# A change to a kernel

A Trainium2 kernel in raw Bass. Each change is traced through the code before it is run; then its result is given, and at the end why.

## The inputs

From the reference program:

~~~python
kernel_name = 'mk_xattn_ffn_d1_seqx_r4_8d4906'
~~~

The reference program's inputs, by name, type and shape:

~~~text
x: float32 [4, 1024, 256]
ctx_1024: float32 [4, 154, 256]
L0_xattn_Wk: float32 [256, 256]
L0_xattn_Wv: float32 [256, 256]
L0_xattn_bv: float32 [256]
L0_xattn_Wq: float32 [256, 256]
L0_xattn_bq: float32 [256]
L0_xattn_Wo: float32 [256, 256]
L0_xattn_bo: float32 [256]
L0_ffn_shared_w1: float32 [1024, 256]
L0_ffn_shared_w2: float32 [256, 1024]
L0_ffn_experts_w1: float32 [8, 1024, 256]
L0_ffn_experts_w2: float32 [8, 256, 1024]
L0_ffn_gate_w: float32 [8, 256]
~~~

## The kernel

This version passes the check below. Parts that the changes do not touch are left out, as marked.

~~~python
from contextlib import ExitStack
import concourse.bass as bass
from concourse import mybir
F32 = mybir.dt.float32
F16 = mybir.dt.float16
BF16 = mybir.dt.bfloat16
I32 = mybir.dt.int32
U32 = mybir.dt.uint32
ALU = mybir.AluOpType
ACT = mybir.ActivationFunctionType
AX = mybir.AxisListType
SUM = bass.bass_isa.ReduceOp.add
P = 128
def xattn_moe_kernel(nc, x, ctx_in, Wk, Wv, bv, Wq, bq, Wo, bo, sw1, sw2, ew1, ew2, gate_w, out):
    B, S, D = x.shape
    C = ctx_in.shape[1]
    E, HID, _ = ew1.shape
    KD = D // P
    KH = HID // P
    C2 = C - P
    NT = B * S // P
    JT = S // P
    R = 2 * P
    SHARED = B * S // R
    ROUTED = (2 * B * S + E * (R - 1)) // R
    SH1 = 9
    SH2 = SHARED - SH1
    NF = SHARED + ROUTED
    HALVES = 2 * ROUTED
    BANKS = HID * R // P // 512
    CB = KH // BANKS
    NS = E + 1
    SLOT = 4 * KD * HID
    EPS = 1e-5
    ROW_SCALE_LOG = 11
    ROW_SCALE = float(1 << ROW_SCALE_LOG)
    NEG_SCALE = -float(D) ** -0.5
# ... lines 38 to 43 stand in the diff
    sb_list = ExitStack()
    with sb_list as es:
        def sb(name, shape, dt):
# ... lines 47 to 49 left out
        rows_dram = nc.dram_tensor("ln_rows", [NT * P, 2 * D], F16, kind="Internal").ap()
# ... lines 51 to 54 left out
        work = sb("work", [P, 5120], F32)
# ... lines 56 to 79 left out
        tab = sb("tab", [P, 3, NF], F32)
        woff = sb("woff", [P, NF], I32)
        tok = sb("tok", [P, HALVES], U32)
        idx = sb("idx", [P, 2], U32)
        slot_u = sb("slot_u", [P, 2, NT], U32)
        gates = sb("gates", [P, 2, NT], F32)
        wflat = wts[:, :, :].rearrange("p s n -> p (s n)")
        NSL = NS - 1
        att = wts[:, NSL, :].bitcast(F32)
# ... lines 89 to 111 left out
        xn = work[:, 0:512].rearrange("p (u d) -> p u d", u=2)
        xnT = work[:, 512:1024].rearrange("p (u k t) -> p u k t", u=2, k=2)
        sc = work[:, 1024:1024 + 2 * C].rearrange("p (u c) -> p u c", u=2)
# ... lines 115 to 121 stand in the diff
                    t[:, 1024:2048].bitcast(F16).rearrange("p (u d) -> p u d", u=4))
        ln_beside = ln_buffers(work[:, 1920:3968])
# ... lines 124 to 132 stand in the diff
        def by_token(t):
            return t.rearrange("p (i e) -> p i e", e=E)
# ... lines 135 to 137 left out
        m1, m2, sel1, sel2, ex, den = (nt32[:, i, :] for i in range(6))
# ... lines 139 to 143 left out
        RC = 16
        CHUNKS = 2 * NT // RC
# ... lines 146 to 150 left out
        tkf = rout[:, 1280:1280 + 2 * HALVES]
# ... lines 152 to 157 left out
        ps = [es.enter_context(nc.psum_tensor(f"bank{i}", [P, 512], F32)) for i in range(8)]
# ... lines 159 to 163 left out
        pY, pT16 = ps[4], ps[5][:, :].bitcast(F16).rearrange("p (s k t) -> p s k t", s=2, k=2)
        pPre, pTot, pTok = ps[6], ps[7], ps[6]
        names = """x0 x1 x2 x3 w_in c_in b_in const_ready ones_ready u_ready bv_bc u_bc su_pe su_ev values_ready dchain
# ... lines 167 to 173 stand in the diff
        raw_in = [sm["raw_in0"], sm["raw_in1"]]
        rows_st = [sm[f"rows{i}"] for i in range(4)]
        grow_in = [sm[f"grow_in{i}"] for i in range(4)]
        block = es.enter_context(nc.Block())
        def alone(eng):
            eng.sem_inc(sm["passed"], 1)
# ... lines 180 to 185 stand in the diff
        def w1_part(slot_off, s, k, lo, n):
            at = slot_off + (s * KD + k) * HID + lo
            return wflat[:, bass.ds(at, n)]
        def w2_part(slot_off, s, c):
            at = slot_off + 2 * KD * HID + (s * KH + c) * D
            return wflat[:, bass.ds(at, D)]
        def tile_pairs(eng, lo, hi, body):
            if lo % 2 and lo < hi:
                body(lo, 1)
                lo += 1
            pairs = (hi - lo) // 2
            if pairs > 1:
                with eng.Fori(lo // 2, lo // 2 + pairs) as t:
                    body(2 * t, 0)
                    body(2 * t + 1, 1)
                lo += 2 * pairs
            while lo < hi:
                body(lo, lo % 2)
                lo += 1
        @block.sync
        def _(sp):
# ... lines 207 to 219 left out
            def load_w1(t, src):
                if not isinstance(t, int) or t > 0:
                    sp.wait_ge(sm["wt_ps"], 8 * t - 4)
                sp.dma_start(raws[0].rearrange("p (c d) -> p c d", c=KH), src).then_inc(raw_in[0], 16)
            def load_w2(t, src):
                if not isinstance(t, int) or t > 0:
                    sp.wait_ge(sm["wt_ps"], 8 * t)
                sp.dma_start(raws[1].rearrange("p (a h) -> p a h", a=KD), src).then_inc(raw_in[1], 16)
            load_w1(0, sw1.rearrange("(c p) d -> p c d", p=P))
            load_w2(0, sw2.rearrange("(a p) h -> p a h", p=P))
            def load_expert_w1(t):
                load_w1(t, ew1[bass.ds(t - 1, 1)].rearrange("a (c p) d -> p (a c) d", p=P))
            def load_expert_w2(t):
                load_w2(t, ew2[bass.ds(t - 1, 1)].rearrange("a (q p) h -> p (a q) h", p=P))
            def store_rows(z, w, zrow):
                sp.wait_ge(sm["z_lo"], AHEAD + z + 1)
# ... lines 236 to 252 stand in the diff
                sp.wait_ge(sm["y_done"], j + SH1 + 1)
                sp.dma_start(y_dram[bass.ds(j * R, R), :].rearrange("(h p) d -> p h d", p=P),
                             ybuf.rearrange("p (h d) -> p h d", h=2)).then_inc(sm["y_store"], 16)
            tile_pairs(sp, 0, ROUTED, store_y)
            for i in range(0, NT, 2):
                sp.wait_ge(sm["comb_done"], i + 2)
                if i // 2 >= SH1:
                    sp.wait_ge(sm["y_done"], ROUTED + i // 2 + 1)
# ... lines 261 to 263 left out
            sp.wait_ge(sm["out_st"], 16 * NT // 2)
        @block.gpsimd
        def _(pool):
            n = [0]
            def link(ins):
                n[0] += 1
                ins.then_inc(sm["pchain"], 1)
                pool.wait_ge(sm["pchain"], n[0])
# ... lines 272 to 290 left out
            def across(t, m):
                pool.wait_ge(sm["raw_sq"], 4 * t + 2 * m + 2)
                if not isinstance(t, int) or t > 0:
                    pool.wait_ge(sm["scale_ready"], 2 * t + m - 1)
                alone(pool)
                pool.partition_all_reduce(asq[:, m, :], psq[:, m, :], P, SUM)\
                    .then_inc(sm["all_sq"], 1)
            def low(z, w):
                pool.wait_ge(sm["z_hi"], z + 1)
                zf, _, zrow = ln_beside
# ... lines 301 to 314 stand in the diff
                pool.wait_ge(sm["xg_t"], tau)
                alone(pool)
                pool.dma_start(xg[:, :, :], rows_dram[bass.ds(i * R, R), :].rearrange("(h p) d -> p h d", p=P))\
                    .then_inc(sm["rows_in"], 32)
            def rows_by_slot(j, u):
                pool.wait_ge(sm["xg_t"], j + SH1)
                alone(pool)
                pool.tensor_copy(idx[:, :], tok[:, bass.ds(2 * j, 2)]).then_inc(sm["idx_ready"], 1)
                pool.wait_ge(sm["idx_ready"], j + 1)
                alone(pool)
                for h in range(2):
# ... lines 326 to 337 stand in the diff
                if i >= 4:
                    pool.wait_ge(sm["comb_done"], i - 3)
# ... lines 340 to 356 left out
        def _(pe):
# ... lines 358 to 360 left out
            def bank_read(step):
                batch, part = divmod(step - 9, 3)
# ... lines 363 to 460 left out
            def values(i, u, b):
                pe.wait_ge(sm["ptt_done"], 2 * i + 2)
                if not isinstance(i, int) or i > 0:
                    pe.wait_ge(sm["x2_done"], i)
                pe.matmul(pPV[:, 0:D], pT[:, u, 0, :], vct[:, bass.ds(b, 1), 0, :].rearrange("p a d -> p (a d)"),
                          start=True, stop=False)
                pe.matmul(pPV[:, 0:D], pT[0:C2, u, 1, :],
                          vct[0:C2, bass.ds(b, 1), 1, :].rearrange("p a d -> p (a d)"),
                          start=False, stop=True).then_inc(sm["pv_ps"], 1)
            def weight_bank(t, g):
# ... lines 471 to 476 left out
                for r in range(4):
                    if m == 0:
                        k, c = g // 2, (g % 2) * 4 + r
                        src = raws[0][:, c * D + k * P:c * D + (k + 1) * P]
                    else:
                        c, a = 2 * (g - 4) + r // 2, r % 2
                        src = raws[1][:, a * HID + c * P:a * HID + (c + 1) * P]
# ... lines 484 to 486 left out
            def step(i, t, s, b1, b3, beside=lambda place: None):
# ... lines 488 to 502 left out
            def transpose_z(z, w, bufs):
                pe.wait_ge(sm["z_done"], z + 1)
                for k in range(KD):
                    last = pe.transpose(pZT[:, k * P:(k + 1) * P],
                                        bufs[0][:, w % 2, k * P:(k + 1) * P], identf[:, :])
                last.then_inc(sm["zt_ps"], 1)
            def logits(z, w, bufs):
                pe.wait_ge(sm["ztt_done"], AHEAD + z + 1)
                for k in range(KD):
                    last = pe.matmul(pLG[:, bass.ds(z * E, E)], bufs[1][:, w % 2, k, :], gateT[:, k, :],
                                     start=(k == 0), stop=(k == 1))
# ... lines 514 to 537 stand in the diff
                    pe.wait_ge(sm["xt_done"], tau)
                if isinstance(tau, int) and tau == 1:
                    pe.wait_ge(sm["wlo"], 8 * NS)
                for h in range(2):
                    for s in range(2):
                        for k in range(KD):
                            last = pe.transpose(pT16[:, s, k, h * P:(h + 1) * P],
                                                xg[:, h, s * D + k * P:s * D + (k + 1) * P], ident16[:, :])
                last.then_inc(sm["xg_t"], 1)
            def up(tau, u, g, off):
                n = BANKS * tau + g
                if g == 0:
                    pe.wait_ge(sm["xt_done"], tau + 1)
                if not isinstance(tau, int) or tau > 0:
                    pe.wait_ge(sm["silu_done"], n - BANKS + 1)
                for r in range(CB):
                    c = g * CB + r
                    first = True
# ... lines 556 to 562 stand in the diff
                pe.wait_ge(sm["lo_done"], BANKS * tau + g + 1)
                if g == 0 and (not isinstance(tau, int) or tau > 0):
                    pe.wait_ge(sm["y_done"], tau)
                for r in range(CB):
                    c = g * CB + r
                    for sw, sh in ((0, 0), (0, 1), (1, 0)):
                        for h in range(2):
                            first = g == 0 and r == 0 and sw == 0 and sh == 0
                            last = pe.matmul(
                                pY[:, h * D:(h + 1) * D],
                                hring[:, g, sh, r * R + h * P:r * R + (h + 1) * P],
                                w2_part(off, sw, c), start=first and h == 0,
                                stop=(g == BANKS - 1 and r == CB - 1 and sw == 1), skip_group_check=True)
                last.then_inc(sm["y_ps"], 1)
            def offset(tau):
# ... lines 578 to 590 stand in the diff
                    down(tau - 1, 3, old)
                if more:
# ... lines 593 to 599 left out
            def fixed(tau):
# ... lines 601 to 607 left out
            def invert(c):
                pe.wait_ge(sm["oneh_ready"], c + 1)
                for q in range(RC):
                    for h in range(2):
                        last = pe.matmul(pTok[:, h * HALVES:(h + 1) * HALVES], oh_pos[:, q, :],
                                         oh_row[h][:, q, :], start=(c == 0 and q == 0 and h == 0),
                                         stop=(c == CHUNKS - 1 and q == RC - 1), skip_group_check=True)
                last.then_inc(sm["tok_ps"], 1)
# ... lines 616 to 629 stand in the diff
                        logits(z - 1, (z - 1) % 4, ln_last)
                    if z < NT:
                        transpose_z(z, z % 4, ln_last)
            ffn(0, 0, fixed, None, beside=lambda g: beside_first(0, g))
            for tau in range(1, SH1):
# ... lines 635 to 645 stand in the diff
            tile_pairs(pe, tau + 1, NF - 1, lambda tau, u: ffn(tau, u, fixed, fixed))
            ffn(NF - 1, (NF - 1) % 2, fixed, fixed, more=False)
# ... lines 648 to 650 left out
        def _(act):
            def take(step):
                act.wait_ge(sm["su_pe"], step + 1)
# ... lines 654 to 692 left out
            def weight_high(t, g):
                m, q = g // 4, pW[g]
                if g % 4 == 0:
                    act.wait_ge(sm["scale_ready"], 2 * t + m + 1)
                act.wait_ge(sm["wt_ps"], 8 * t + g + 1)
                alone(act)
                at = t * SLOT + (m * 2 * KD * HID) + (g % 4) * 512
                act.activation(wflat[:, bass.ds(at, 512)], q[:, :], ACT.Copy,
                               scale=wscale[:, m, bass.ds(t, 1)]).then_inc(sm["whi"], 1)
            def raw_squares(t, m, h):
                n = 4 * t + 2 * m + h
                act.wait_ge(raw_in[m], 16 * t + 16)
                if not isinstance(t, int) or t > 0:
                    act.wait_ge(sm["all_sq"], 2 * t + m - 1)
                if not isinstance(t, int) or n > 0:
                    act.wait_ge(sm["raw_sq"], n)
                act.activation(squares, raws[m][:, h * 1024:(h + 1) * 1024], ACT.Square,
                               accum_out=psq[:, m, h:h + 1]).then_inc(sm["raw_sq"], 1)
            def high(z, w, bufs):
                act.wait_ge(sm["z_done"], z + 1)
                act.wait_ge(rows_st[w % 4], 4 * (AHEAD + z - w % 4))
                act.activation(bufs[2][:, w % 4, 0:D], bufs[0][:, w % 2, :], ACT.Copy).then_inc(sm["z_hi"], 1)
            def z_to_sbuf(z, w, bufs):
                act.wait_ge(sm["zt_ps"], AHEAD + z + 1)
                act.wait_ge(sm["lg_ps"], AHEAD + z - 1)
                act.activation(bufs[1][:, w % 2, :, :].rearrange("p k t -> p (k t)"), pZT, ACT.Copy)\
                    .then_inc(sm["ztt_done"], 1)
            def att(i, b, j):
# ... lines 721 to 759 stand in the diff
                    n = BANKS * tau + g
                    act.wait_ge(sm["h_ps"], n + 1)
                    if not isinstance(tau, int) or n >= 2:
                        act.wait_ge(sm["lo_done"], n - 1)
                    alone(act)
                    act.activation(sring[:, g % 2, :], pH[g][:, :], ACT.Silu,
                                   scale=tab[:, 0, bass.ds(tau, 1)]).then_inc(sm["silu_done"], 1)
                    act.wait_ge(sm["silu_done"], n + 1)
# ... lines 768 to 770 left out
                    act.activation(hring[:, g, 0, :], sring[:, g % 2, :], ACT.Copy,
                                   scale=tab[:, 1, bass.ds(tau, 1)]).then_inc(sm["hi_done"], 1)
# ... lines 773 to 791 stand in the diff
        @block.vector
        def _(dve):
            n = [0]
            def link(ins):
# ... lines 796 to 819 stand in the diff
            dve.wait_ge(sm["ones_ready"], 1)
            dve.wait_ge(sm["b_in"], 64)
            link(dve.tensor_scalar(bvbc[:, 0, :], ones_f, bv_c[:, 0:1], None, ALU.mult))
            dve.tensor_scalar(bvbc[:, 1, :], ones_f, bv_c[:, 1:2], None, ALU.mult).then_inc(sm["bv_bc"], 1)
            for i in range(NT):
                if i % JT == 0:
                    dve.wait_ge(sm[f"x{i // JT}"], 16)
                last = dve.bn_stats(stats[:, i, :], xres[:, i, :])
            link(last)
# ... lines 829 to 835 stand in the diff
                dve.wait_ge(sm["su_ev"], 9)
                link(dve.tensor_tensor(vct[:, b, 0, :], q[:, 0:D], cbs, ALU.add))
                dve.tensor_tensor(vct[0:C2, b, 1, :], q[0:C2, D:2 * D], cbs[0:C2, :], ALU.add)\
                    .then_inc(sm["values_ready"], 1)
            def scale(t, m):
# ... lines 841 to 854 left out
            def weight_low(t, g):
                m, q = g // 4, pW[g]
                at = t * SLOT + (m * 2 * KD * HID) + (g % 4) * 512
                dve.wait_ge(sm["whi"], 8 * t + g + 1)
                dve.scalar_tensor_tensor(out=wflat[:, bass.ds(at + KD * HID, 512)], in0=q[:, :],
                                         scalar=wscale[:, m, bass.ds(t, 1)], in1=wflat[:, bass.ds(at, 512)],
                                         op0=ALU.mult, op1=ALU.subtract).then_inc(sm["wlo"], 1)
# ... lines 862 to 878 left out
            def add_attention(i, u):
                dve.wait_ge(sm["rinv_done"], i + 1)
                dve.wait_ge(sm["pv_ps"], i + 1)
                dve.scalar_tensor_tensor(out=row(i), in0=pPV[:, 0:D], scalar=rinv[:, u:u + 1], in1=row(i),
                                         op0=ALU.mult, op1=ALU.add).then_inc(sm["x2_done"], 1)
            def statistics(i):
                dve.wait_ge(sm["x2_done"], i + 1)
                alone(dve)
                dve.bn_stats(stats[:, bass.ds(i, 1), :].rearrange("p a s -> p (a s)"), row(i))\
# ... lines 888 to 894 stand in the diff
                dve.wait_ge(sm["z_lo"], AHEAD + z - 1)
                dve.tensor_scalar(bufs[0][:, w % 2, :], row(z), mean[:, bass.ds(z, 1)], rstd[:, bass.ds(z, 1)],
                                  ALU.subtract, ALU.mult).then_inc(sm["z_done"], 1)
            def low(z, w, bufs):
# ... lines 899 to 956 stand in the diff
            link(dve.tensor_scalar(hsc[:, :], wscale[:, 0, :], 2.0 ** -8, None, ALU.mult))
            link(dve.tensor_tensor(inv2[:, :], hsc[:, :], wscale[:, 1, :], ALU.mult))
            link(dve.tensor_scalar(inv2[:, :].bitcast(I32), inv2[:, :].bitcast(I32), -1.0, ONE2,
# ... lines 960 to 970 stand in the diff
                dve.scalar_tensor_tensor(out=hring[:, g, 1, :], in0=sring[:, g % 2, :],
                                         scalar=tab[:, 1, bass.ds(tau, 1)], in1=hring[:, g, 0, :],
                                         op0=ALU.mult, op1=ALU.subtract).then_inc(sm["lo_done"], 1)
            def add_shared(i, tau):
                dve.wait_ge(sm["y_ps"], BANKS * tau + BANKS)
                two = xres[:, bass.ds(2 * i, 2), :].rearrange("p a d -> p (a d)")
                dve.scalar_tensor_tensor(out=two, in0=pY[:, :], scalar=inv2[:, 0:1], in1=two,
                                         op0=ALU.mult, op1=ALU.add).then_inc(sm["y_done"], 1)
# ... lines 979 to 982 left out
            def expert_rows(tau):
                dve.wait_ge(sm["y_ps"], BANKS * tau + BANKS)
                if not isinstance(tau, int) or tau > SH1:
                    dve.wait_ge(sm["y_store"], 16 * (tau - SH1))
                dve.tensor_scalar(ybuf, pY[:, :], tab[:, 2, bass.ds(tau, 1)], None, ALU.mult)\
                    .then_inc(sm["y_done"], 1)
# ... lines 989 to 998 stand in the diff
                beside(2)
                hidden_low(tau, 3)
# ... lines 1001 to 1010 stand in the diff
                        second_norm(z + 1, (z + 1) % 4, ln_last)
                    low(z, z % 4, ln_last)
            def over_experts(t):
                return t.rearrange("p (i a) -> p i a", a=1).to_broadcast([P, NT, E])
            def choose():
                dve.wait_ge(sm["lg_ps"], AHEAD + NT)
                link(dve.tensor_copy(lg, pLG))
                first = efirst[:, :].rearrange("p (a e) -> p a e", a=1).to_broadcast([P, NT, E])
# ... lines 1019 to 1062 left out
            def one_hot(c):
# ... lines 1064 to 1066 left out
                if c:
                    dve.wait_ge(sm["tok_ps"], c)
# ... lines 1069 to 1071 left out
                link(dve.tensor_tensor(oh_row[0], iota_b[:, 0:HALVES].rearrange("p (a n) -> p a n", a=1)
                                       .to_broadcast([P, RC, HALVES]),
                                       spread(halff[:, k, i0:i0 + RC], HALVES), ALU.is_equal))
# ... lines 1075 to 1086 stand in the diff
                    return t.rearrange("p (a e) -> p a e", a=1).to_broadcast([P, ROUTED, E])
                link(dve.tensor_tensor(eoh, tiles(iot[:, :]), experts(cinc), ALU.is_ge))
                link(dve.tensor_reduce(ejf, eoh, AX.X, ALU.add))
                link(dve.tensor_scalar(ejf, ejf, float(E - 1), None, ALU.min))
                link(dve.tensor_scalar(woff[:, SH1:SH1 + ROUTED], ejf, 1.0, float(SLOT), ALU.add, ALU.mult))
                link(dve.tensor_tensor(eoh, experts(ioe[:, :]), tiles(ejf), ALU.is_equal))
# ... lines 1093 to 1103 stand in the diff
                if tau == 2:
# ... lines 1105 to 1113 stand in the diff
            def combine(i):
                q = i % 4
# ... lines 1116 to 1155 left out
~~~

## The check

Each version is built for the chip and then run in the instruction-level simulator with its race detector on. The run must end, and the outputs must be finite and agree with the reference within bounds. A version can fail by a data race, a semaphore race, a deadlock, NaN or inf, wrong values, a read of memory that it has not written, or a refusal by the build. The simulator fills memory that was never written with NaN and refuses most reads of bytes that still belong to an earlier tile.

## Change 1, to the kernel above

~~~diff
--- before.py
+++ after.py
@@ -38,6 +38,7 @@
     LAST = NT - JT
     GROUP = 4
     MOMENT_STEPS = 17
+    LN_LAG = 12
     AHEAD = 4
     CONSTANTS = 7
     assert KD == 2 and CB * R == 512 and D * 2 == 512 and NT % 4 == 0
@@ -115,7 +116,7 @@
         pT = work[:, 1408:1920].rearrange("p (u k t) -> p u k t", u=2, k=2)
         rout = sb("rout", [P, 2048], F32)
         raws = [stage[:, :], rout[:, :]]
-        squares = work[:, 3968:4480].bitcast(BF16)
+        squares = work[:, 4608:5120].bitcast(BF16)
         def ln_buffers(t):
             return (t[:, 0:512].rearrange("p (u d) -> p u d", u=2),
                     t[:, 512:1024].rearrange("p (u k t) -> p u k t", u=2, k=2),
@@ -124,9 +125,10 @@
         ln_last = ln_buffers(stage[:, :])
         hring = work[:, 0:2048].bitcast(F16).rearrange("p (g s n) -> p g s n", g=BANKS, s=2)
         sring = work[:, 2048:3072].rearrange("p (g n) -> p g n", g=2)
-        xT = work[:, 3072:4096].bitcast(F16).rearrange("p (u s k t) -> p u s k t", u=2, s=2, k=2)
+        xT = [work[:, a:a + 512].bitcast(F16).rearrange("p (s k t) -> p s k t", s=2, k=2)
+              for a in (4608, 3072)]
         xg = work[:, 4096:4608].bitcast(F16).rearrange("p (h d) -> p h d", h=2)
-        ybuf = work[:, 4608:5120]
+        ybuf = work[:, 3584:4096]
         def table(i):
             return rout[:, 256 * i:256 * (i + 1)]
         lg, tmp, oh1, oh2, lg2, incl, slotf, rmask = (table(i) for i in range(8))
@@ -167,7 +169,7 @@
             pchain raw_in0 raw_in1 raw_sq all_sq scale_step moment_step scale_ready wt_ps whi wlo xn_done xt_ps
             xnt_done sc_ps sc_sum sc_done exp_done pt_ps ptt_done pv_ps rinv_done x2_done stat_done
             z_done z_hi z_lo zt_ps ztt_done lg_ps rows0 rows1 rows2 rows3 gate_diff gate_exp mask_ready count_ps
-            oneh_ready tok_ps routed_ready tabs0 rows_in xg_t xt_done h_ps silu_done hi_done lo_done
+            oneh_ready tok_ps routed_ready slots_ready tabs0 rows_in xg_t xt_done h_ps silu_done hi_done lo_done
             y_ps y_done y_store idx_ready grow_in0 grow_in1 grow_in2 grow_in3 comb_part
             comb_done out_st passed""".split()
         sm = {n: sem(n) for n in names}
@@ -180,6 +182,10 @@
         def combined(m):
             ends = [0] + [min(-(-NT * q // (SH2 - 1)), 2 * (SH1 + q)) for q in range(1, SH2)] + [NT]
             return range(ends[m - 1], ends[m])
+        FULL = -(-LN_LAG // JT)
+        def of_first(b):
+            return isinstance(b, int) and b == 0
+        LAST_BANKS = ((0, 1, 2), (3, 4), (5, 6, 7))
         def last_norm(tau, g):
             z = LAST + BANKS * tau + g - 2
             return z if LAST <= z <= NT else None
@@ -236,17 +242,20 @@
                 sp.dma_start(rows_dram[bass.ds(z * P, P), :], zrow[:, w, :]).then_inc(rows_st[w], 16)
             for q in range(4):
                 sp.sem_inc(rows_st[q], 4 * AHEAD)
-            for t in (1, 2):
-                load_expert_w1(t)
-                load_expert_w2(t)
-            with sp.Fori(1, B) as b:
-                for h in range(2):
-                    load_expert_w1(2 * b + 1 + h)
-                    for q in range(2):
-                        store_rows(b * JT - JT + 4 * h + q, q, ln_beside[2])
-                    load_expert_w2(2 * b + 1 + h)
-                    for q in range(2, 4):
-                        store_rows(b * JT - JT + 4 * h + q, q, ln_beside[2])
+            SLOTS0 = LN_LAG // 4
+            for t in range(SLOTS0):
+                load_expert_w1(t + 1)
+                load_expert_w2(t + 1)
+            with sp.Fori(SLOTS0, NS - 1) as t:
+                z = 4 * t - LN_LAG
+                store_rows(z, 0, ln_beside[2])
+                load_expert_w1(t + 1)
+                store_rows(z + 1, 1, ln_beside[2])
+                store_rows(z + 2, 2, ln_beside[2])
+                load_expert_w2(t + 1)
+                store_rows(z + 3, 3, ln_beside[2])
+            for q in range(4):
+                store_rows(LAST - 4 + q, q, ln_beside[2])
             for z in range(LAST, NT):
                 store_rows(z, z % 4, ln_last[2])
             def store_y(j, u):
@@ -301,14 +310,26 @@
                 pool.tensor_tensor(zrow[:, w % 4, D:2 * D], zf[:, w % 2, :], zrow[:, w % 4, 0:D],
                                    ALU.subtract).then_inc(sm["z_lo"], 1)
             pool.sem_inc(sm["z_lo"], AHEAD)
-            for t, m in ((0, 0), (0, 1), (1, 0), (1, 1), (2, 0)):
-                across(t, m)
-            with pool.Fori(1, B) as b:
-                for w in range(JT):
-                    if w % 2 == 1:
-                        across(2 * b + (w + 1) // 4, (w + 1) // 2 % 2)
-                    low(b * JT - JT + w, w)
-            across(NS - 1, 1)
+            across(0, 0)
+            for t in range(LN_LAG // 4):
+                across(t, 1)
+                across(t + 1, 0)
+            def slot_part(t):
+                z = 4 * t - LN_LAG
+                low(z, 0)
+                across(t, 1)
+                low(z + 1, 1)
+                low(z + 2, 2)
+                if not isinstance(t, int):
+                    across(t + 1, 0)
+                low(z + 3, 3)
+            with pool.Fori(LN_LAG // 4, NS - 1) as t:
+                slot_part(t)
+            for q in range(2):
+                pool.wait_ge(rows_st[q], 4 * (AHEAD + 4))
+            pool.dma_start(xg[:, :, :], rows_dram[0:R, :].rearrange("(h p) d -> p h d", p=P))\
+                .then_inc(sm["rows_in"], 32)
+            slot_part(NS - 1)
             for q in range(4):
                 pool.wait_ge(rows_st[q], 4 * (AHEAD + LAST))
             def rows_in_order(i, tau, u):
@@ -326,12 +347,10 @@
                     pool.indirect_dma_start(xg[:, h, :], None, rows_dram,
                                             bass.IndirectOffsetOnAxis(idx[:, h:h + 1], 0))\
                         .then_inc(sm["rows_in"], 16)
-            pool.dma_start(xg[:, :, :], rows_dram[0:R, :].rearrange("(h p) d -> p h d", p=P))\
-                .then_inc(sm["rows_in"], 32)
             tile_pairs(pool, 1, SH1, lambda i, u: rows_in_order(i, i, u))
             for q in range(4):
                 pool.wait_ge(rows_st[q], 4 * (AHEAD + NT))
-            pool.wait_ge(sm["routed_ready"], 1)
+            pool.wait_ge(sm["slots_ready"], 1)
             tile_pairs(pool, 0, ROUTED, rows_by_slot)
             def gather_outputs(i):
                 q = i % 4
@@ -514,24 +533,32 @@
                 last.then_inc(sm["lg_ps"], 1)
             pe.sem_inc(sm["zt_ps"], AHEAD)
             pe.sem_inc(sm["lg_ps"], AHEAD)
-            for i in range(JT):
-                step(i, i // 4, i % 4, 0, 0)
-            with pe.Fori(1, B) as b:
+            def norm_beside(i, s):
+                z = i - LN_LAG
+                if not isinstance(i, int) or z > 0:
+                    logits(z - 1, (s + 3) % 4, ln_beside)
+                transpose_z(z, s, ln_beside)
+            def batch(b):
                 for j in range(JT):
+                    i = b * JT + j
                     def beside(place):
-                        if place == 0:
-                            if j > 0:
-                                logits(b * JT - JT + j - 1, j - 1, ln_beside)
-                            transpose_z(b * JT - JT + j, j, ln_beside)
-                    step(b * JT + j, b * (JT // 4) + j // 4, j % 4, b if j >= 1 else b - 1,
-                         b if j >= 3 else b - 1, beside)
-                logits(b * JT - 1, JT - 1, ln_beside)
-            for i in range(NT, NT + 3):
+                        if place == 0 and (not isinstance(i, int) or i >= LN_LAG):
+                            norm_beside(i, j % 4)
+                    step(i, b * (JT // 4) + j // 4, j % 4, b if j >= 1 or of_first(b) else b - 1,
+                         b if j >= 3 or of_first(b) else b - 1, beside)
+            for b in range(FULL):
+                batch(b)
+            with pe.Fori(FULL, B) as b:
+                batch(b)
+            for i in range(NT, NT + 4):
                 if i - 1 < NT:
                     scores(i - 1, (i - 1) % 2, B - 1)
                 if i - 2 < NT:
                     transpose_p(i - 2, i % 2)
-                values(i - 3, (i - 3) % 2, B - 1)
+                norm_beside(i, i % 4)
+                if i - 3 < NT:
+                    values(i - 3, (i - 3) % 2, B - 1)
+            logits(LAST - 1, 3, ln_beside)
             def transpose_rows(tau, u):
                 pe.wait_ge(sm["rows_in"], 32 * tau + 32)
                 if not isinstance(tau, int) or tau > 0:
@@ -556,7 +583,7 @@
                     for k in range(KD):
                         for sw, sx in ((0, 0), (0, 1), (1, 0)):
                             last = pe.matmul(pH[g][:, r * R:(r + 1) * R], w1_part(off, sw, k, c * P, P),
-                                             xT[:, u, sx, k, :], start=first, stop=(k == 1 and sw == 1))
+                                             xT[u][:, sx, k, :], start=first, stop=(k == 1 and sw == 1))
                             first = False
                 last.then_inc(sm["h_ps"], 1)
             def down(tau, g, off):
@@ -578,13 +605,17 @@
                 if isinstance(tau, int) and (tau < SH1 or tau >= SH1 + ROUTED):
                     return 0
                 return pe.value_load(woff[0:1, bass.ds(tau, 1)], min_val=0, max_val=E * SLOT)
-            def ffn(tau, u, now, before, more=True, beside=lambda g: None):
+            def ffn(tau, u, now, before, more=True, beside=lambda g: None, late=False):
                 off = now(tau)
+                if late:
+                    transpose_rows(tau, u)
+                    down(tau - 1, 2, before(tau - 1))
                 up(tau, u, 0, off)
                 beside(0)
                 if before is not None:
                     old = before(tau - 1)
-                    down(tau - 1, 2, old)
+                    if not late:
+                        down(tau - 1, 2, old)
                 up(tau, u, 1, off)
                 beside(1)
                 if before is not None:
@@ -616,14 +647,16 @@
             pe.wait_ge(sm["const_ready"], CONSTANTS)
             pe.wait_ge(sm["wlo"], 8 * (NS - 1))
             transpose_rows(0, 0)
-            for g in range(4):
+            for g in LAST_BANKS[0]:
                 if g == 1:
                     pe.wait_ge(sm["xt_done"], 1)
                 weight_bank(NS - 1, g)
             def beside_first(tau, g):
                 if tau == 0 and g < 2:
-                    for q in (0, 1):
-                        weight_bank(NS - 1, 4 + 2 * g + q)
+                    for q in LAST_BANKS[g + 1]:
+                        weight_bank(NS - 1, q)
+                if g == 3 and 5 <= tau < 5 + CHUNKS:
+                    invert(tau - 5)
                 z = last_norm(tau, g)
                 if z is not None:
                     if z > LAST:
@@ -635,11 +668,8 @@
                 ffn(tau, tau % 2, fixed, fixed, more=tau < SH1 - 1, beside=lambda g: beside_first(tau, g))
                 if tau == 3:
                     count()
-                if 5 <= tau < 5 + CHUNKS:
-                    invert(tau - 5)
-            transpose_rows(SH1, SH1 % 2)
             pe.wait_ge(sm["routed_ready"], 1)
-            ffn(SH1, SH1 % 2, offset, fixed)
+            ffn(SH1, SH1 % 2, offset, fixed, late=True)
             tile_pairs(pe, SH1 + 1, SH1 + ROUTED, lambda tau, u: ffn(tau, u, offset, offset))
             tau = SH1 + ROUTED
             ffn(tau, tau % 2, fixed, offset)
@@ -721,39 +751,37 @@
                 one = not isinstance(i, int)
                 s = j % 4
                 t, tp = b * (JT // 4) + j // 4, b * (JT // 4) + (j - 1) // 4
-                z = b * JT - JT + j
+                z = i - LN_LAG
                 if one or i < NT:
                     x_to_sbuf(i, s % 2)
                 if one or 0 < i <= NT:
                     weight_high(tp, 2 * ((j - 1) % 4) + 1)
                 if one or 0 <= i - 1 < NT:
                     exponentials(i - 1, (s - 1) % 2, (s - 1) % 4)
-                if (one or i < NT) and s % 2 == 1:
+                if (one or i < NT or s < 2) and s % 2 == 1:
                     raw_squares(t + s // 2, 1 - s // 2, 1)
-                if one:
-                    high(z, j, ln_beside)
+                if one or z >= 0:
+                    high(z, s, ln_beside)
                 if one or 0 <= i - 2 < NT:
                     p_to_sbuf(i - 2, s % 2)
                 if one or i < NT:
                     weight_high(t, 2 * s)
-                if one:
-                    z_to_sbuf(z, j, ln_beside)
-                if (one or i < NT) and s % 2 == 0:
+                if one or z >= 0:
+                    z_to_sbuf(z, s, ln_beside)
+                if (one or i < NT or s < 2) and s % 2 == 0:
                     raw_squares(t + s // 2, 1 - s // 2, 0)
             act.sem_inc(sm["ztt_done"], AHEAD)
             for h in range(2):
                 raw_squares(0, 0, h)
-            for j in range(JT):
-                att(j, 0, j)
-            with act.Fori(1, B) as b:
+            for i in range(FULL * JT):
+                att(i, i // JT, i % JT)
+            with act.Fori(FULL, B) as b:
                 for j in range(JT):
                     att(b * JT + j, b, j)
-            for j in range(2):
+            for j in range(4):
                 att(NT + j, B, j)
-            for h in range(2):
-                raw_squares(NS - 1, 1, h)
             act.wait_ge(sm["x2_done"], NT)
-            for g in range(4):
+            for g in LAST_BANKS[0]:
                 weight_high(NS - 1, g)
             def hidden(tau, u, beside=lambda g: None):
                 for g in range(BANKS):
@@ -773,19 +801,20 @@
                     beside(g)
             def beside_first(tau, g):
                 if tau == 0 and g < 2:
-                    for q in (0, 1):
-                        weight_high(NS - 1, 4 + 2 * g + q)
+                    for q in LAST_BANKS[g + 1]:
+                        weight_high(NS - 1, q)
                 z = last_norm(tau, g)
                 if z is not None and z < NT:
                     high(z, z % 4, ln_last)
                     z_to_sbuf(z, z % 4, ln_last)
-            act.wait_ge(sm["tabs0"], 1)
+            for q in range(4):
+                act.wait_ge(rows_st[q], 4 * (AHEAD + LAST))
+            act.wait_ge(sm["tabs0"], 6)
             for tau in range(3):
                 hidden(tau, tau % 2, lambda g: beside_first(tau, g))
-            tile_pairs(act, 3, SH1 - 1, hidden)
             act.wait_ge(sm["gate_diff"], 1)
             act.activation(ex, m2, ACT.Exp, scale=1.0 / ROW_SCALE).then_inc(sm["gate_exp"], 1)
-            hidden(SH1 - 1, (SH1 - 1) % 2)
+            tile_pairs(act, 3, SH1, hidden)
             act.wait_ge(sm["routed_ready"], 1)
             tile_pairs(act, SH1, SH1 + ROUTED, hidden)
             tile_pairs(act, SH1 + ROUTED, NF, hidden)
@@ -796,24 +825,36 @@
                 n[0] += 1
                 ins.then_inc(sm["dchain"], 1)
                 dve.wait_ge(sm["dchain"], n[0])
-            def moments(at, n, target, step):
+            def moment_step(q, at, n, target, linked):
                 st, mu = stats[:, bass.ds(at, n), :], mean[:, bass.ds(at, n)]
                 y, a, v, b = rstd[:, bass.ds(at, n)], nt_a[:, 0:n], nt_v[:, 0:n], nt_b[:, 0:n]
                 k = 1.0 / target ** 2
-                step(dve.tensor_tensor(a, st[:, :, 1], st[:, :, 4], ALU.add))
-                step(dve.tensor_scalar(mu, a, 0.5, None, ALU.mult))
-                step(dve.tensor_tensor(a, st[:, :, 1], st[:, :, 4], ALU.subtract))
-                step(dve.scalar_tensor_tensor(out=b, in0=a, scalar=0.25 * k, in1=a, op0=ALU.mult, op1=ALU.mult))
-                step(dve.tensor_tensor(v, st[:, :, 2], st[:, :, 5], ALU.add))
-                step(dve.tensor_scalar(v, v, k / D, k * EPS, ALU.mult, ALU.add))
-                step(dve.tensor_tensor(v, v, b, ALU.add))
-                step(dve.tensor_scalar(b.bitcast(I32), v.bitcast(I32), -0.5, float(0x5F3759DF), ALU.mult, ALU.add))
-                for q in range(3):
-                    step(dve.scalar_tensor_tensor(out=a, in0=b, scalar=-0.5, in1=b, op0=ALU.mult, op1=ALU.mult))
-                    step(dve.tensor_tensor(a, a, v, ALU.mult))
-                    last = dve.scalar_tensor_tensor(out=b if q < 2 else y, in0=a, scalar=1.5, in1=b,
-                                                    op0=ALU.add, op1=ALU.mult)
-                    step(last)
+                if q == 0:
+                    linked(dve.tensor_tensor(a, st[:, :, 1], st[:, :, 4], ALU.add))
+                elif q == 1:
+                    linked(dve.tensor_scalar(mu, a, 0.5, None, ALU.mult))
+                elif q == 2:
+                    linked(dve.tensor_tensor(a, st[:, :, 1], st[:, :, 4], ALU.subtract))
+                elif q == 3:
+                    linked(dve.scalar_tensor_tensor(out=b, in0=a, scalar=0.25 * k, in1=a,
+                                                    op0=ALU.mult, op1=ALU.mult))
+                elif q == 4:
+                    linked(dve.tensor_tensor(v, st[:, :, 2], st[:, :, 5], ALU.add))
+                elif q == 5:
+                    linked(dve.tensor_scalar(v, v, k / D, k * EPS, ALU.mult, ALU.add))
+                elif q == 6:
+                    linked(dve.tensor_tensor(v, v, b, ALU.add))
+                elif q == 7:
+                    linked(dve.tensor_scalar(b.bitcast(I32), v.bitcast(I32), -0.5, float(0x5F3759DF),
+                                             ALU.mult, ALU.add))
+                elif (q - 8) % 3 == 0:
+                    linked(dve.scalar_tensor_tensor(out=a, in0=b, scalar=-0.5, in1=b,
+                                                    op0=ALU.mult, op1=ALU.mult))
+                elif (q - 8) % 3 == 1:
+                    linked(dve.tensor_tensor(a, a, v, ALU.mult))
+                else:
+                    linked(dve.scalar_tensor_tensor(out=b if q < MOMENT_STEPS - 1 else y, in0=a, scalar=1.5,
+                                                    in1=b, op0=ALU.add, op1=ALU.mult))
             def row(i):
                 return xres[:, bass.ds(i, 1), :].rearrange("p a d -> p (a d)")
             dve.memset(ones_f, 1.0).then_inc(sm["ones_ready"], 1)
@@ -829,7 +870,8 @@
             dve.wait_ge(sm["u_ready"], 1)
             link(dve.tensor_scalar(ubc[:, 0, :], ones_f, u_c[:, 0:1], None, ALU.mult))
             dve.tensor_scalar(ubc[:, 1, :], ones_f, u_c[:, 1:2], None, ALU.mult).then_inc(sm["u_bc"], 1)
-            moments(0, NT, 1.0, link)
+            for q in range(MOMENT_STEPS):
+                moment_step(q, 0, NT, 1.0, link)
             for b in range(B):
                 dve.wait_ge(sm["su_pe"], 9 + 3 * b + 3)
                 q = ps[(11 + 3 * b) % 4]
@@ -888,7 +930,7 @@
                     .then_inc(sm["stat_done"], 1)
             def rows_to_sbuf(tau, u):
                 dve.wait_ge(sm["xg_t"], tau + 1)
-                dve.tensor_copy(xT[:, u, :, :, :].rearrange("p s k t -> p (s k t)"),
+                dve.tensor_copy(xT[u].rearrange("p s k t -> p (s k t)"),
                                 pT16.rearrange("p s k t -> p (s k t)")).then_inc(sm["xt_done"], 1)
             def second_norm(z, w, bufs):
                 dve.wait_ge(sm["zt_ps"], AHEAD + z - 1)
@@ -899,58 +941,60 @@
                 dve.wait_ge(sm["z_hi"], z + 1)
                 dve.tensor_tensor(bufs[2][:, w % 4, D:2 * D], bufs[0][:, w % 2, :], bufs[2][:, w % 4, 0:D],
                                   ALU.subtract).then_inc(sm["z_lo"], 1)
-            def group_moments(g):
-                k = [0]
-                def step(ins):
-                    k[0] += 1
-                    ins.then_inc(sm["moment_step"], 1)
-                    dve.wait_ge(sm["moment_step"], g * MOMENT_STEPS + k[0])
-                dve.wait_ge(sm["stat_done"], (g + 1) * GROUP)
-                moments(g * GROUP, GROUP, ROW_SCALE, step)
-                assert k[0] == MOMENT_STEPS
+            def group_moment(g, q):
+                if q == 0:
+                    dve.wait_ge(sm["stat_done"], (g + 1) * GROUP)
+                else:
+                    dve.wait_ge(sm["moment_step"], g * MOMENT_STEPS + q)
+                moment_step(q, g * GROUP, GROUP, ROW_SCALE,
+                            lambda ins: ins.then_inc(sm["moment_step"], 1))
             def att(i, b, j):
                 one = not isinstance(i, int)
                 s, sp_ = j % 4, (j - 1) % 4
                 t, tp = b * (JT // 4) + j // 4, b * (JT // 4) + (j - 1) // 4
-                beside_ln = one or JT <= i < NT
+                moments_beside = one or i >= 2 * GROUP
+                def moment(place):
+                    q = 5 * s + place
+                    if moments_beside and q < MOMENT_STEPS:
+                        group_moment(b * (JT // GROUP) + j // GROUP - 2, q)
                 scored, added = one or 0 <= i - 1 < NT, one or 0 <= i - 4 < NT
-                if beside_ln:
-                    second_norm(b * JT - JT + j, j, ln_beside)
-                if (one or i < NT) and s % 2 == 0:
+                if one or i >= LN_LAG:
+                    dve.wait_ge(sm["moment_step"], MOMENT_STEPS * (b * (JT // GROUP) + j // GROUP - 2))
+                    second_norm(i - LN_LAG, s, ln_beside)
+                if s % 2 == 0:
                     scale(t, s // 2)
                 if one or 0 < i <= NT:
                     weight_low(tp, 2 * sp_)
+                moment(0)
                 if added:
                     row_factor(i - 4, s % 2, s)
                 if scored:
                     negated_scores(i - 1, (s - 1) % 2, b if j >= 1 else b - 1)
+                moment(1)
                 if added:
                     add_attention(i - 4, s % 2)
                 if scored:
                     score_maximum(i - 1, (s - 1) % 2)
+                moment(2)
                 if added:
                     statistics(i - 4)
+                moment(3)
                 if one or 0 < i <= NT:
                     weight_low(tp, 2 * sp_ + 1)
+                moment(4)
                 if one or i + 2 < NT:
                     normalize(i + 2, s % 2)
-                if s == 3 and (one or GROUP < i < NT):
-                    group_moments(b * (JT // GROUP) + j // GROUP - 1)
             normalize(0, 0)
             normalize(1, 1)
-            for j in range(JT):
-                att(j, 0, j)
-            with dve.Fori(1, B - 1) as b:
+            for i in range(FULL * JT):
+                att(i, i // JT, i % JT)
+            with dve.Fori(FULL, B - 1) as b:
                 for j in range(JT):
                     att(b * JT + j, b, j)
             for j in range(JT):
                 att(LAST + j, B - 1, j)
-            for j in range(4):
+            for j in range(3):
                 att(NT + j, B, j)
-            dve.wait_ge(sm["z_lo"], AHEAD + LAST)
-            rows_to_sbuf(0, 0)
-            scale(NS - 1, 0)
-            scale(NS - 1, 1)
             ONE2 = float(254 << 23)
             link(dve.tensor_scalar(inv1[:, :].bitcast(I32), wscale[:, 0, :].bitcast(I32), -1.0,
                                    ONE2 - float(ROW_SCALE_LOG << 23), ALU.mult, ALU.add))
@@ -960,11 +1004,15 @@
                                    ALU.mult, ALU.add))
             for a, z in ((0, SH1), (SH1 + ROUTED, NF)):
                 for q, src in enumerate((inv1, hsc, inv2)):
-                    link(dve.tensor_copy(tab[:, q, a:z], src[:, 0:1].to_broadcast([P, z - a])))
-            dve.memset(ybuf[:, 0:1], 0.0).then_inc(sm["tabs0"], 1)
-            for g in range(4):
+                    dve.tensor_copy(tab[:, q, a:z], src[:, 0:1].to_broadcast([P, z - a]))\
+                        .then_inc(sm["tabs0"], 1)
+            att(NT + 3, B, 3)
+            dve.wait_ge(sm["z_lo"], AHEAD + LAST)
+            dve.wait_ge(sm["raw_sq"], 4 * NS)
+            rows_to_sbuf(0, 0)
+            for g in LAST_BANKS[0]:
                 weight_low(NS - 1, g)
-            group_moments(NT // GROUP - 1)
+            dve.wait_ge(sm["moment_step"], MOMENT_STEPS * (NT // GROUP - 1))
             dve.wait_ge(sm["const_ready"], CONSTANTS)
             def hidden_low(tau, g):
                 dve.wait_ge(sm["hi_done"], BANKS * tau + g + 1)
@@ -989,10 +1037,10 @@
             def ffn(tau, u, finish, more=True, beside=lambda g: None):
                 hidden_low(tau, 0)
                 beside(0)
+                if finish is not None:
+                    finish(tau - 1)
                 hidden_low(tau, 1)
                 beside(1)
-                if finish is not None:
-                    finish(tau - 1)
                 if more:
                     rows_to_sbuf(tau + 1, 1 - u)
                 hidden_low(tau, 2)
@@ -1001,10 +1049,14 @@
                 beside(3)
             def beside_first(tau, g):
                 if tau == 0 and g < 2:
-                    for q in (0, 1):
-                        weight_low(NS - 1, 4 + 2 * g + q)
+                    for q in LAST_BANKS[g + 1]:
+                        weight_low(NS - 1, q)
                 if (tau, g) == (0, 1):
                     second_norm(LAST, 0, ln_last)
+                if (tau, g) == (0, 2):
+                    for q in range(MOMENT_STEPS):
+                        group_moment(NT // GROUP - 1, q)
+                    dve.wait_ge(sm["moment_step"], MOMENT_STEPS * (NT // GROUP))
                 z = last_norm(tau, g)
                 if z is not None and z < NT:
                     if z + 1 < NT:
@@ -1075,12 +1127,14 @@
                 link(dve.tensor_scalar(oh_row[1], oh_row[0], iota_p[:, 0:1], None, ALU.mult))
                 dve.tensor_tensor(oh_row[0], oh_row[0], spread(iot[:, i0:i0 + RC], HALVES), ALU.mult)\
                     .then_inc(sm["oneh_ready"], 1)
+            def slot_rows():
+                dve.wait_ge(sm["tok_ps"], CHUNKS)
+                link(dve.tensor_copy(tkf, pTok[:, 0:2 * HALVES]))
+                dve.scalar_tensor_tensor(out=tok[:, :], in0=tkf[:, 0:HALVES], scalar=float(P),
+                                         in1=tkf[:, HALVES:2 * HALVES], op0=ALU.mult, op1=ALU.add)\
+                    .then_inc(sm["slots_ready"], 1)
             def tables():
                 cinc = esm[:, 2, :]
-                dve.wait_ge(sm["tok_ps"], CHUNKS)
-                link(dve.tensor_copy(tkf, pTok[:, 0:2 * HALVES]))
-                link(dve.scalar_tensor_tensor(out=tok[:, :], in0=tkf[:, 0:HALVES], scalar=float(P),
-                                              in1=tkf[:, HALVES:2 * HALVES], op0=ALU.mult, op1=ALU.add))
                 def tiles(t):
                     return t.rearrange("p (j a) -> p j a", a=1).to_broadcast([P, ROUTED, E])
                 def experts(t):
@@ -1093,11 +1147,12 @@
                 for q, src in enumerate((inv1, hsc, inv2)):
                     link(dve.tensor_tensor(eot, eoh, experts(src[:, 1:NS]), ALU.mult))
                     link(dve.tensor_reduce(tab[:, q, SH1:SH1 + ROUTED], eot, AX.X, ALU.add))
+                dve.sem_inc(sm["routed_ready"], 1)
+            def gate_weights():
                 dve.wait_ge(sm["gate_exp"], 1)
                 link(dve.tensor_scalar(den, ex, 1.0, None, ALU.add))
                 link(dve.reciprocal(gates[:, 0, :], den))
-                dve.tensor_tensor(gates[:, 1, :], ex, gates[:, 0, :], ALU.mult)\
-                    .then_inc(sm["routed_ready"], 1)
+                link(dve.tensor_tensor(gates[:, 1, :], ex, gates[:, 0, :], ALU.mult))
             for tau in range(SH1):
                 ffn(tau, tau % 2, front if tau else None, more=tau < SH1 - 1,
                     beside=lambda g: beside_first(tau, g))
@@ -1105,9 +1160,12 @@
                     choose()
                 if tau == 3:
                     places()
+                if tau == 3:
+                    tables()
+                    gate_weights()
                 if 4 <= tau < 4 + CHUNKS:
                     one_hot(tau - 4)
-            tables()
+            slot_rows()
             rows_to_sbuf(SH1, SH1 % 2)
             ffn(SH1, SH1 % 2, front)
             tile_pairs(dve, SH1 + 1, SH1 + ROUTED, lambda tau, u: ffn(tau, u, expert_rows))
~~~

### Trace

1. Hunks in order.
- `LN_LAG = 12`; `squares` moves to work[4608:5120].
- `xT` becomes two views, 4608 and 3072; `ybuf` goes to 3584:4096.
- Semaphore `slots_ready`; `FULL`, `of_first`, `LAST_BANKS`.
- sync: stores and expert loads per weight slot.
- pool: `slot_part`, first `xg` DMA earlier, wait on `slots_ready`.
- PE: LN 12 tiles behind, tail of 4, `late`, `invert` inside `ffn`, last weight banks 3/2/3.
- ACT: same lag, `tabs0` at 6, Exp earlier.
- DVE: moments spread over `moment(place)`, `finish` earlier, `tables` and `gate_weights` at tau 3.

2. Sizes. CB*R = 512 gives CB = 2; BANKS = 4, HID = 1024, KH = 8. x0..x3 give B = 4; the removed expert loads end at 2B, so NS = 9. JT = 8, NT = 32, LAST = 24, FULL = 2, CHUNKS = 4, SH1 = 9.

3. Does sync cover all work? Loads 1..3, then t = 3..7 load 4..8. Stores are 4t-12+0..3 = 0..19, then 20..23, then 24..31. Each is made once.

4. Pool: across(0,0), (0,1), (1,0) ... (3,0); the loop t = 3..7 gives (3,1),(4,0) ... (7,1),(8,0); `slot_part(8)` gives (8,1). That is 18 in order. low covers 0..23.

5. Cycle among loads, stores and squares at t = 3? store(0) needs `high(0)` in ACT att(12). load_w1(4) waits wt_ps 28, met by tile 13. `raw_squares(4,0,0)` sits at the end of ACT att(14), needing store(0) and that load. across(4,0) follows low(2), whose `high` is earlier in att(14), and wants raw_sq 18 from att(15), before DVE's scale(4,0) at 16. No cycle.

6. Tail. ACT j = 0,1 run `raw_squares(8,1,0)` and `(8,1,1)`; (8,0) ran at tiles 30,31, so raw_sq reaches 36. DVE att(34) runs scale(8,1), needing across(8,1), which needs low(20) and raw_sq 36: both available. PE i = 32..35 transposes z = 20..23, each after DVE's second_norm at the start of that att. att(35) needs add_attention(30), from values(30) at i = 33. `values` ends at 31, i = 34. This closes.

7. Moments. Group g runs at i = 4g+8..4g+11 with q = 5s+place below 17. q = 0 waits stat_done 4(g+1); statistics(4g+3) was issued at i = 4g+7. second_norm(0) at i = 12 waits 17*1; tiles 20..23 wait 17*6 = 102, groups 0..5. Group 6 runs at 32..35, and 17*7 is waited before second_norm(24). Group 7 runs at (0,2) and waits 17*8 before second_norm(25), which needs only group 6; z = 28 comes later. Every later step waits the preceding count, so the chain has no unwaited read-after-write.

8. Early `xg` read: is rows_dram[0:256] written? The wait is `4 * (AHEAD + 4)` = 32 on rows 0 and 1; 16 comes from the seed and 16 from stores z = 0, 1. `high(4)` waits the same 32 before store 4 can exist, so no other DMA can fill the count. xg is 4096:4608, clear of ln_beside (1920:3968) and the new squares.

9. xT[0] overlaps squares. `dve.wait_ge(sm["raw_sq"], 4 * NS)` precedes `rows_to_sbuf(0, 0)`. xT[1] and ybuf overlap ln_beside rows at 2944:3968. DVE reaches rows_to_sbuf(1) only after hidden_low(0,1), behind ACT hidden(0), which waited rows_st 112 = 16 + 6*16, every store below 24. sring overlaps bufs[1], read by `logits(LAST - 1)`; ACT writes it after h_ps, whose matmul follows those logits in PE order. Since MATMULs complete in program order, as the Trainium skill's TensorE page says, this holds. Whether an omitted setup buffer lies at 4608:5120 when `squares` is first written is not printed.

10. PSUM. up(0,0) overwrites bank 0. It waits xt_done 1, raised after att(NT+3), so all DVE attention reads precede it; bank 0's own attention reader is ACT, which PE waited for in `scores(31)`. The wait on xt_done 1 at g == 1 remains, and `wlo` 72 before the second row transpose also remains. Weight bank 3 reads `stage` later, in beside(0), while second_norm(24) writes `stage`; DVE issues that after weight_low(8,7), hence after all eight weight banks. The lines defining `pW` and its waits are not printed. With the regrouping, DVE and ACT drain 3,4 in beside(0) and 5,6,7 in beside(1), matching PE, and PE issues up(0,1) before its second set. No cycle appears.

11. tabs0: two ranges times three copies = 6, and ACT waits 6. wscale of slot 8 is complete before `inv1`, since scale(8,0) and (8,1) are in the first three tail calls. inv2 has two linked instructions ahead.

12. `finish` moved before hidden_low(tau,1). It needs y_ps of down(tau-1,3), which PE issues after up(tau,1), needing only the previous tile's lo_done. PE's beside(1) at tau 1 transposes z = 27; DVE made z_done 28 in beside(0), before finish. PE is never behind hidden_low(tau,1) here.

13. Exp now precedes hidden(3). Could gate_diff come only after DVE ffn(3)? Then ACT would hang. The increment is not printed; the name order gate_diff, gate_exp, mask_ready, count_ps and its operand m2 suggest `choose()`, run after ffn(2). `choose` needs logits(31), at PE (2,2): fine. Then gate_weights at tau 3 finds gate_exp reachable.

14. `tables()` before `one_hot`. woff and tab columns 9..47 are not read until `routed_ready`, incremented by a sequencer op after a linked instruction's wait. `eoh`, `eot` and `ejf` are defined in omitted lines; if they overlay what one_hot reads (`halff`), values would go wrong. The printed lines do not show that. tok has its own `slots_ready`, waited by pool, and slot_u comes from earlier places().

15. invert(tau-5) at (5..8, g=3) waits oneh_ready 1..4; one_hot(0..3) follow DVE ffn(4..7). one_hot(1) waits tok_ps 1 from PE tau 5. slot_rows after ffn(8) waits 4. No cycle; pTok is bank 6, apart from pH, pY and pT16.

16. `late`: PE at tau 9 does transpose_rows(9), down(8,2), up(9,0). Rows come from pool after slots_ready, which needs nothing from down(8,2). The order down 2 then 3 is kept and pY accumulates as before. rows_to_sbuf(9) follows slot_rows and satisfies xt_done 10.

17. Weighing: no printed line yields a fault. The riskiest new access is the `xT[0]` write over `squares`, closed by the raw_sq 36 wait. What remains is unseen aliasing of the table scratch moved ahead of one_hot, and the place of gate_diff. The forecast is that the version should pass.

Verdict before the run: it passes the check (chance of passing: 77 in 100).

### Result

The version passed the check.

## Why change 1 passed

A near version failed with a data race:

~~~text
RaceCondition: Single-core race (core 0)
WRITE(work) without proper synchronization with prior op READ(work) that updates rows0 to 112, but this WRITE only waited on rows0 >= 96. The prior op is SDMA packets on HWDGE queue of SP (qSPDynamicHW) engines 0,1,2,3,4,5,6,7,8,9,10,11,12,13,14,15 (#58 on engine 0).
Prior Instruction I-162 :  SP DMACopy wait:S[z_lo]>=25 out=[dt.float16@ln_rows_set+1310720:[[512, 128], [1, 512]]] in=[dt.float16@work_set+5888:[[10240, 128], [1, 512]]] queue=qSPDynamicHW mode=Copy oob_is_err=True cce_op=AluOpType.bypass single_packet=False ant_dge_precooked=True  update:S[rows0]+=16
[cut]
~~~

From that version to this one:

~~~diff
--- before.py
+++ after.py
@@ -808,4 +808,6 @@
                     high(z, z % 4, ln_last)
                     z_to_sbuf(z, z % 4, ln_last)
+            for q in range(4):
+                act.wait_ge(rows_st[q], 4 * (AHEAD + LAST))
             act.wait_ge(sm["tabs0"], 6)
             for tau in range(3):
~~~

The easiest place to break was the reuse of `work` when attention gives way to the feed-forward part. `ln_beside` puts its row ring at columns 2944:3968. `sring` is 2048:3072, so its second half (2560:3072) overlaps row slot 0 (2944:3200), which the SP store of row block 20 still reads.

Before the change, pool waited for `4 * (AHEAD + LAST)` = 112 on all four `rows_st` before the first `xg` load. The chain `rows_in`, `xg_t`, `xt_done`, `h_ps` passed that order on to ACT. The change moves the load ahead of that wait, behind only 32 on two semaphores. The added ACT loop before `hidden` restores the order.

The near version differs only by that loop. Its message names the SP copy with `z_lo` >= 25, so z = 20, reading float16 offset 5888, which is column 2944, and raising `rows0` to 112. The write had seen only 96, the amount that `high(20)` waits for. The writing instruction is cut; likely it is ACT's `Silu` into `sring` for g = 1.

The deciding rule, from the code and the message, is that a compute engine may overwrite a DMA's source only once it knows that DMA to be complete, here by a wait on its full completion count. The Trainium skill's DMA page agrees that only the full increment shows completion.

On a chip. No chip run of this version is shown, and a pass in the simulator leaves that open.

The trace in hindsight. The forecast was right. Step 9 decided it: it cites ACT's wait for 112 and counts six stores on the slot. It applies that wait to `xT[1]` and `ybuf`; for `sring` it names only `bufs[1]`, missing the row ring at 2944:3072. It also does not say that moving the `xg` load removed the old order.

Step 6 is false in "att(35) needs add_attention(30)": att(35) adds 31, from `values(31)` at i = 34, while att(34) adds 30. The conclusion stands.

Step 13 guessed where `gate_diff` is raised. Steps 9, 10 and 14 met left-out lines: setup buffers, `pW` and table scratch. The pass settles these doubts for the simulator. Step 17 ranked the `xT[0]` write over `squares` as riskiest, closed by the `raw_sq` wait; a version without that wait was not run.

To carry over. When a load is moved ahead of a semaphore wait, list every later writer that the wait ordered through the load's chain, and check by column range that each is still ordered, by its own wait or through another engine's, after the completion of every DMA reading those bytes.
